# Gated cross-attention followed by a top-1 routed mixture-of-experts gated feed-forward

A Trainium2 kernel in raw Bass, and a series of changes to it. Each change is traced through the code, then its result is given.

The kernel normalises the input, runs masked cross-attention for four batches and adds the gated result to the residual in `x1`. It then normalises again, routes each token to one of eight experts, and scatters the rows with their token numbers into `slots`, grouped by expert. A loop over 15 tiles of 128 rows loads `xs`, transposes it, multiplies by the chosen expert's weights, forms `u` from a sigmoid gate, projects to `yb`, adds the row gathered into `x1g`, and scatters `res` to `out`. Each engine runs its own `step(s)`, which handles tiles `s + 2`, `s + 1`, `s` and `s - 1` at different stages, with two slots in most buffers. Semaphores counted once per tile, or 16 per transfer, order the engines and the DMAs.

## The inputs

The reference program's inputs, by name, type and shape:

~~~text
x: float32 [4, 256, 128]
ctx_2048: float32 [4, 256, 256]
mask_BxS2_fk1: float32 [4, 256]
g_xattn: float32 [1]
g_ffn: float32 [1]
L0_xattn_W_src: float32 [256, 256]
L0_xattn_b_src: float32 [256]
L0_xattn_W_tgt: float32 [128, 128]
L0_xattn_b_tgt: float32 [128]
L0_xattn_W_out: float32 [128, 256]
L0_xattn_b_out: float32 [128]
L0_ffn_router_w: float32 [128, 8]
L0_ffn_router_b: float32 [8]
L0_ffn_w1: float32 [8, 128, 1024]
L0_ffn_b1: float32 [8, 1024]
L0_ffn_w2: float32 [8, 512, 128]
L0_ffn_b2: float32 [8, 128]
~~~

## The kernel

This version passes the check below. Parts that the changes do not touch are left out, as marked.

~~~python
import concourse.bass as bass
from concourse import mybir
from contextlib import ExitStack
B, S, D, F = 4, 256, 128, 256
H, HD = 8, 16
HP = 32
G, HG = 2, 4
P = 128
N = B * S
NT = N // P
E, HID = 8, 512
ROUTED = NT + E - 1
HC = HID // P
PAY = D + 1
EPS = 1e-5
MASKED = -2.0 ** 100
NOWHERE = 4 * N
A_WK, A_BQK, A_MASK, A_GATES, A_END = 0, 512, 516, 524, 526
B_ID, B_WQ, B_RW, B_RB, B_TRI, B_THR, B_PRI, B_ROW, B_TILE, B_TROW = 0, 128, 384, 392, 400, 528, 592, 600, 616, 736
B_END = 751
C_WV, C_WOX, C_WOA, C_BV, C_BO, C_END = 0, 256, 384, 512, 640, 768
assert B_TROW + ROUTED == B_END
def build(nc, x, ctxT, mask3, pack_a, pack_b, pack_c, w1, b1, w2, b2, out):
    f32, f32r, bf16, i32 = mybir.dt.float32, mybir.dt.float32r, mybir.dt.bfloat16, mybir.dt.int32
    ALU, ACT, AX = mybir.AluOpType, mybir.ActivationFunctionType, mybir.AxisListType
    ds = bass.ds
    slots = nc.dram_tensor("slots", (E * N + P, PAY), f32).ap()
    x1_dram = nc.dram_tensor("x1_dram", (N, D), f32).ap()
    with ExitStack() as ctx:
        def sb(name, shape, dt=f32):
            return ctx.enter_context(nc.sbuf_tensor(name, shape, dt))
        def sem(name):
            return ctx.enter_context(nc.semaphore(name))
# ... lines 34 to 71 left out
        qbd = sb("qbd", [P, 2, G, HG, S])
        probs = sb("probs", [P, G, 2, HG, S])
        o_sb = sb("o_sb", [P, G * S])
        rec = sb("rec", [P, 4, HG])
        attn = sb("attn", [P, 2, G, HG * HD])
        attnT = sb("attnT", [P, S])
        bot = sb("bot", [P, D])
        pay = sb("pay", [P, NT, PAY])
        xn2T = sb("xn2T", [P, S])
        xb = sb("xb", [P, NT, D])
# ... lines 82 to 84 left out
        def carve(*shape):
            n = 1
            for d in shape:
                n *= d
            v = early[:, taken[0]:taken[0] + n]
            taken[0] += n
            return v.rearrange("p (a b) -> p a b", a=shape[0]) if len(shape) == 2 else v
        ctx_sb, maskkq, xn, x_sb = carve(2, N), carve(2, N), carve(NT, D), carve(NT, D)
        bmv, a_sb = carve(NT, D), carve(A_END)
        wk_sb = a_sb[:, A_WK:A_WK + 2 * G * P].rearrange("p (f o) -> p f o", f=2)
        bqk_sb = a_sb[:, A_BQK:A_BQK + 2 * G].rearrange("p (s g) -> p s g", s=2)
        assert taken[0] <= E * 2 * HID
        mask3b = probs[0:3, 0, 0, :, :].rearrange("p a b -> p (a b)")
        mask3t = q2[0:3, :, :, :].rearrange("p a b c -> p (a b c)")
        gsb, asb = k1[:, 0, :].rearrange("p (a b) -> p a b", a=2), k1[:, 1, :].rearrange("p (a b) -> p a b", a=2)
        sg, u = q1[:, 0, :].rearrange("p (a b) -> p a b", a=2), q1[:, 1, :].rearrange("p (a b) -> p a b", a=2)
        gT = xb[:, :, :].rearrange("p t d -> p (t d)").rearrange("p (a b) -> p a b", a=2)
        lg = sb("lg", [P, 2, E])
        lmax = sb("lmax", [P, 2])
        hit = sb("hit", [P, 2, E])
        key = sb("key", [P, 2, E])
        kmax = sb("kmax", [P, 2])
        onehot = sb("onehot", [P, NT, E], bf16)
        before = sb("before", [P, NT + 1, E], bf16)
        over = sb("over", [P, E, E])
        ntile = sb("ntile", [P, E])
# ... lines 111 to 113 left out
        posf = sb("posf", [P, 2])
        pos = sb("pos", [P, NT], i32)
        past = sb("past", [P, ROUTED, E])
        npast = sb("npast", [P, ROUTED])
        expert = sb("expert", [P, ROUTED], i32)
        skip = sb("skip", [P, E])
        skipped = sb("skipped", [P, ROUTED, E])
        rowsum = sb("rowsum", [P, ROUTED])
        rowplus = sb("rowplus", [P, ROUTED])
        first_row = sb("first_row", [P, ROUTED], i32)
        fill = sb("fill", [P, PAY])
        xs = sb("xs", [P, 2, PAY])
        ids = sb("ids", [P, ROUTED], i32)
        x1g = sb("x1g", [P, 2, D])
        xT = sb("xT", [P, 2, P])
        yb = sb("yb", [P, 2, D])
        res = sb("res", [P, 2, D])
        bank = [ctx.enter_context(nc.psum_tensor(f"bank{i}", [P, 512], f32)) for i in range(8)]
        x_in, ctx_in, mask_in, a_in, b_in, c_in = map(sem, "x_in ctx_in mask_in a_in b_in c_in".split())
        w1_in, w2_in, b1_in = map(sem, "w1_in w2_in b1_in".split())
        pool_set, chain, pchain, achain = map(sem, "pool_set dve_step pool_step act_step".split())
        mask3_rdy, mask_ps, mask_rdy, var_rdy, rstd_rdy, xn_rdy = map(
            sem, "mask3_rdy mask_ps mask_rdy var_rdy rstd_rdy xn_rdy".split())
        xnT_ps, xnT_rdy, kq_ps, kq_rdy, kqr_rdy, v_ps, v_rdy, bmv_rdy, tg_rdy, xb_rdy = map(
            sem, "xnT_ps xnT_rdy kq_ps kq_rdy kqr_rdy v_ps v_rdy bmv_rdy tg_rdy xb_rdy".split())
        s1_ps, max_rdy, mt_ps, q2_rdy, qbd_rdy, s2_ps, exp_rdy, av_ps, o_rdy = map(
            sem, "s1_ps max_rdy mt_ps q2_rdy qbd_rdy s2_ps exp_rdy av_ps o_rdy".split())
        sum_ps, attn_rdy, proj_ps, var2_rdy, rstd2_rdy, xn2_rdy, xn2T_ps, xn2T_rdy, lg_ps, lg_rdy, hot_rdy = map(
            sem, "sum_ps attn_rdy proj_ps var2_rdy rstd2_rdy xn2_rdy xn2T_ps xn2T_rdy lg_ps lg_rdy hot_rdy".split())
        rank_ps, pos_rdy, expert_rdy, row_rdy, filled, id_rdy, sent, b2t_rdy, x1_rdy, x1_out, maskcol_rdy, col_rdy = map(
            sem, "rank_ps pos_rdy expert_rdy row_rdy filled id_rdy sent b2t_rdy x1_rdy x1_out maskcol_rdy col_rdy".split())
        oT_ps, norm_rdy, aT_ps = map(sem, "oT_ps norm_rdy aT_ps".split())
        ids_rdy, yb_rdy = sem("ids_rdy"), sem("yb_rdy")
        x1g_in = [sem("x1g_in0"), sem("x1g_in1")]
        xs_in = [sem("xs_in0"), sem("xs_in1")]
        out_done = [sem("out_done0"), sem("out_done1")]
        xT_ps, xT_rdy, hg_ps, ha_ps, g_rdy, a_rdy, sg_rdy, u_rdy, gT_ps, gT_rdy, y_ps, fin_rdy = map(
            sem, "xT_ps xT_rdy hg_ps ha_ps g_rdy a_rdy sg_rdy u_rdy gT_ps gT_rdy y_ps fin_rdy".split())
        block = ctx.enter_context(nc.Block())
        first_steps, loop_steps, last_steps = range(-2, 3), 5, range(13, ROUTED + 1)
        def steps(eng, step):
            for s in first_steps:
                step(s, s % 2, s // 2)
            with eng.Fori(0, loop_steps) as it:
                step(it * 2 + 3, 1, it + 1)
                step(it * 2 + 4, 0, it + 2)
            for s in last_steps:
                step(s, s % 2, s // 2)
        def is_tile(i):
            return not isinstance(i, int) or 0 <= i < ROUTED
        def is_first(i):
            return isinstance(i, int) and i == 0
        def later(i, lag):
            return not isinstance(i, int) or i >= lag
        @block.sync
        def _(sp):
            sp.dma_start(x_sb, x.rearrange("(t p) d -> p t d", p=P)).then_inc(x_in, 16)
            for half in range(2):
                cols = slice(half * 512, half * 512 + 512)
                sp.dma_start(ctx_sb[:, :, cols], ctxT.rearrange("(f p) t -> p f t", p=P)[:, :, cols]).then_inc(ctx_in, 16)
            sp.dma_start(c_sb[:, :], pack_c).then_inc(c_in, 16)
            sp.dma_start(w1_sb[:, :].rearrange("p (e f) -> p e f", e=E), w1.rearrange("e p f -> p e f")).then_inc(w1_in, 16)
            sp.dma_start(w2_sb[:, :].rearrange("p (e c d) -> p e c d", e=E, c=HC),
                         w2.rearrange("e (c p) d -> p e c d", p=P)).then_inc(w2_in, 16)
            sp.wait_ge(v_rdy, NT)
            sp.wait_ge(kq_rdy, 8)
            sp.wait_ge(xb_rdy, 1)
            sp.dma_start(b1_sb[:, :], b1.rearrange("e f -> (e f)").partition_broadcast(P)).then_inc(b1_in, 16)
            sp.dma_start(b2_sb[:, :], b2.rearrange("e f -> (e f)").partition_broadcast(P)).then_inc(b1_in, 16)
            for b in range(B):
                sp.wait_ge(x1_rdy, b + 1)
                sp.dma_start(x1_dram[b * S:(b + 1) * S, :].rearrange("(t p) d -> p t d", p=P),
                             x1[:, 2 * b:2 * b + 2, :]).then_inc(x1_out, 16)
            sp.wait_ge(row_rdy, 1)
            sp.wait_ge(sent, 16 * NT)
            def load(i, par):
                r = sp.value_load(first_row[0:1, ds(i, 1)], min_val=0, max_val=E * N)
                if later(i, 2):
                    sp.wait_ge(xT_ps, i - 1)
                    sp.wait_ge(ids_rdy, i - 1)
                sp.dma_start(xs[:, par, :], slots[ds(r, P), :]).then_inc(xs_in[par], 16)
            load(0, 0)
            load(1, 1)
            def step(s, par, half):
                if is_tile(s + 2) and later(s, 0):
                    load(s + 2, par)
            steps(sp, step)
            for par in range(2):
                sp.wait_ge(out_done[par], 16 * ((ROUTED + 1 - par) // 2))
        @block.gpsimd
        def _(pool):
            nc.gpsimd.memset(ones_bf[:, :], 1.0).then_inc(pool_set, 1)
            nc.gpsimd.memset(half_neg[:, :], -0.5).then_inc(pool_set, 1)
            nc.gpsimd.memset(fill[:, 0:D], 0.0).then_inc(pool_set, 1)
            nc.gpsimd.iota(fill[:, D:PAY].bitcast(i32), pattern=[[0, 1]], base=NOWHERE,
                           channel_multiplier=0).then_inc(pool_set, 1)
            nc.gpsimd.iota(pay[:, :, D:PAY].bitcast(i32), pattern=[[P, NT], [0, 1]], base=0,
                           channel_multiplier=1).then_inc(id_rdy, 1)
            def inverse_roots(n0, n1, var, tmp, root, ready, value, done):
                pool.wait_ge(ready, value)
                nc.gpsimd.tensor_scalar(tmp[:, n0:n1], var[:, n0:n1, 1], EPS, None, ALU.add).then_inc(pchain, 1)
                pchained[0] += 1
                pool.wait_ge(pchain, pchained[0])
                nc.gpsimd.tensor_tensor(root[:, n0:n1], tmp[:, n0:n1], half_neg[:, n0:n1], ALU.pow).then_inc(done, 1)
            pchained = [0]
            pool.wait_ge(pool_set, 4)
            inverse_roots(0, NT, mv, veps, rstd, var_rdy, 1, rstd_rdy)
            nc.gpsimd.memset(negmax[:, :, :, :, :], 0.0).then_inc(pool_set, 1)
            nc.gpsimd.memset(vpad[:, :, :, HD:HD + 1], 1.0).then_inc(pool_set, 1)
            nc.gpsimd.memset(vpad[:, :, :, HD + 1:HP], 0.0).then_inc(pool_set, 1)
            nc.gpsimd.memset(qbd[:, :, :, :, :], 0.0).then_inc(pool_set, 1)
            nc.gpsimd.memset(before[:, 0, :], 0.0).then_inc(pool_set, 1)
            nc.gpsimd.memset(ones_f[:, :], 1.0).then_inc(pool_set, 1)
            pool.wait_ge(a_in, 16)
            nc.gpsimd.tensor_copy(maskcol_sb[:, :], a_sb[:, A_MASK:A_MASK + NT]).then_inc(maskcol_rdy, 1)
            pool.wait_ge(c_in, 16)
            pool.wait_ge(maskcol_rdy, 1)
            nc.gpsimd.tensor_tensor(bmv, bv_sb.unsqueeze(1).broadcast_to([P, NT, D]),
                                    maskcol_sb[:, :].unsqueeze(2).broadcast_to([P, NT, D]), ALU.mult).then_inc(bmv_rdy, 1)
            pool.wait_ge(tg_rdy, 1)
            nc.gpsimd.tensor_scalar(bot[:, :], bo_sb, tg[:, 0:1], None, ALU.mult).then_inc(pchain, 1)
            pchained[0] += 1
            pool.wait_ge(pchain, pchained[0])
            pool.wait_ge(x_in, 16)
            nc.gpsimd.tensor_tensor(xb[:, :, :], x_sb, bot[:, :].unsqueeze(1).broadcast_to([P, NT, D]), ALU.add).then_inc(xb_rdy, 1)
            pool.dma_start(slots.rearrange("(i p) d -> p i d", p=P),
                           fill[:, :].unsqueeze(1).broadcast_to([P, E * N // P + 1, PAY])).then_inc(filled, 16)
            pool.wait_ge(b_in, 16)
            nc.gpsimd.tensor_copy(tri_bf[:, :], b_sb[:, B_TRI:B_TRI + P]).then_inc(pool_set, 1)
            for b in range(B):
                inverse_roots(2 * b, 2 * b + 2, mv2, veps2, rstd2, var2_rdy, b + 1, rstd2_rdy)
                if b == 0:
                    pool.wait_ge(b1_in, 32)
                    nc.gpsimd.tensor_scalar(b2_sb[:, :], b2_sb[:, :], tg[:, 1:2], None, ALU.mult).then_inc(b2t_rdy, 1)
                    pool.wait_ge(filled, 16)
                    pool.wait_ge(id_rdy, 1)
                pool.wait_ge(pos_rdy, b + 1)
                for t in range(2 * b, 2 * b + 2):
                    pool.indirect_dma_start(out=slots, out_offset=bass.IndirectOffsetOnAxis(ap=pos[:, t:t + 1], axis=0),
                                            in_=pay[:, t, :], in_offset=None).then_inc(sent, 16)
            nc.gpsimd.memset(x1g[:, :, :], 0.0).then_inc(pchain, 1)
            pool.wait_ge(pchain, pchained[0] + 1)
            pool.wait_ge(x1_out, 16 * B)
            def step(s, par, half):
                i = s + 1
                if is_tile(i):
                    pool.wait_ge(xs_in[1 - par], 16 * (i // 2 + 1))
                    nc.gpsimd.tensor_copy(ids[:, i:i + 1], xs[:, 1 - par, D:PAY].bitcast(i32)).then_inc(ids_rdy, 1)
                    pool.wait_ge(ids_rdy, i + 1)
                    if later(i, 2):
                        pool.wait_ge(fin_rdy, i - 1)
                    pool.indirect_dma_start(out=x1g[:, 1 - par, :], out_offset=None, in_=x1_dram,
                                            in_offset=bass.IndirectOffsetOnAxis(ap=ids[:, i:i + 1], axis=0),
                                            bounds_check=N - 1, oob_is_err=False).then_inc(x1g_in[1 - par], 16)
                i = s - 1
                if is_tile(i):
                    pool.wait_ge(fin_rdy, i + 1)
                    pool.indirect_dma_start(out=out, out_offset=bass.IndirectOffsetOnAxis(ap=ids[:, i:i + 1], axis=0),
                                            in_=res[:, 1 - par, :], in_offset=None, bounds_check=N - 1,
                                            oob_is_err=False).then_inc(out_done[1 - par], 16)
            for s in range(-2, ROUTED + 1):
                step(s, s % 2, s // 2)
        @block.scalar
        def _(act):
            act.dma_start(m_sb[:, :], mask3).then_inc(mask_in, 16)
            act.dma_start(a_sb, pack_a).then_inc(a_in, 16)
            act.dma_start(b_sb[:, :], pack_b).then_inc(b_in, 16)
            act.wait_ge(pool_set, 1)
            nc.scalar.activation(warm[:, 0:1], ones_bf[0:1, 0:1], ACT.Exp).then_inc(achain, 1)
            for side in range(2):
                act.wait_ge(mask_ps, side + 1)
                for half in range(2):
                    nc.scalar.activation(maskkq[:, side, half * 512:half * 512 + 512], bank[4 + 2 * side + half][:, :],
                                         ACT.Copy).then_inc(mask_rdy, 1)
            for half in range(2):
                act.wait_ge(xnT_ps, half + 1)
                nc.scalar.activation(xnT[:, half * 512:half * 512 + 512], bank[half][:, :], ACT.Copy).then_inc(xnT_rdy, 1)
            act.wait_ge(a_in, 16)
            nc.scalar.activation(tg[:, :], a_sb[:, A_GATES:A_GATES + 2], ACT.Tanh).then_inc(tg_rdy, 1)
            for n, (side, g, half) in enumerate(BLOCKS):
                src, dst = ((k1, k1r), (q1, q1r))[side]
                act.wait_ge(kq_rdy, n + 1)
                nc.scalar.activation(dst[:, g, half * 512:half * 512 + 512], src[:, g, half * 512:half * 512 + 512],
                                     ACT.Copy).then_inc(kqr_rdy, 1)
            act.wait_ge(pool_set, 10)
            def spread_queries(b):
                act.wait_ge(q2_rdy, b + 1)
                if b >= 2:
                    act.wait_ge(s2_ps, 8 * (b - 1))
                for j in range(HG):
                    nc.scalar.activation(qbd[HP * j:HP * (j + 1), b % 2, :, j, :], q2[HP * j:HP * (j + 1), b % 2, :, :],
                                         ACT.Copy).then_inc(qbd_rdy, 1)
            def exponentials(b, g):
                if b >= 1:
                    act.wait_ge(av_ps, 2 * (b - 1) + g + 1)
                for n in range(4):
                    st, hf = n // 2, n % 2
                    m = 8 * b + 4 * g + n
                    act.wait_ge(s2_ps, m + 1)
                    nc.scalar.activation(probs[:, g, st, 2 * hf:2 * hf + 2, :].rearrange("p j t -> p (j t)"),
                                         bank[4 + m % 2][:, :], ACT.Exp, scale=HD ** -0.5).then_inc(exp_rdy, 1)
            for b in range(B + 1):
# ... lines 316 to 318 left out
                if b >= 1:
                    act.wait_ge(aT_ps, b)
                    if b >= 2:
                        act.wait_ge(proj_ps, b - 1)
                    nc.scalar.activation(attnT[:, :], bank[7][:, 0:S], ACT.Copy).then_inc(attn_rdy, 1)
                if b < B:
                    exponentials(b, 1)
                    act.wait_ge(av_ps, 2 * b + 2)
                    if b >= 1:
                        act.wait_ge(oT_ps, b)
                    nc.scalar.activation(o_sb[:, :], bank[6][:, :], ACT.Copy).then_inc(o_rdy, 1)
                if b == B - 1:
                    nc.scalar.activation(warm[:, 1:2], ones_bf[0:1, 0:1], ACT.Sigmoid).then_inc(achain, 1)
                if b >= 1:
                    act.wait_ge(xn2T_ps, b)
                    nc.scalar.activation(xn2T[:, :], bank[7][:, 256:512], ACT.Copy).then_inc(xn2T_rdy, 1)
            def step(s, par, half):
                i = s + 1
                if is_tile(i):
                    act.wait_ge(g_rdy, i + 1)
                    if later(i, 2):
                        act.wait_ge(u_rdy, i - 1)
                    nc.scalar.activation(sg[:, 1 - par, :], gsb[:, 1 - par, :], ACT.Sigmoid).then_inc(sg_rdy, 1)
                i = s + 2
                if is_tile(i):
                    act.wait_ge(xT_ps, i + 1)
                    if later(i, 2):
                        act.wait_ge(ha_ps, i - 1)
                    nc.scalar.activation(xT[:, par, :], bank[4][:, 0:P], ACT.Copy).then_inc(xT_rdy, 1)
                i = s
                if is_tile(i):
                    act.wait_ge(gT_ps, i + 1)
                    if later(i, 2):
                        act.wait_ge(y_ps, i - 1)
                    nc.scalar.activation(gT[:, par, :], bank[5][:, :], ACT.Copy).then_inc(gT_rdy, 1)
            steps(act, step)
        @block.vector
        def _(dve):
            linked = [0]
            def link(ins):
                ins.then_inc(chain, 1)
                linked[0] += 1
                dve.wait_ge(chain, linked[0])
# ... lines 362 to 380 left out
            def keys_queries(n):
                side, g, half = BLOCKS[n]
                cols = slice(half * 512, half * 512 + 512)
                dve.wait_ge(kq_ps, n + 1)
                nc.vector.scalar_tensor_tensor((k1, q1)[side][:, g, cols], bank[KQ_BANK[n]][:, :],
                                               bqk_sb[:, 1 - side, g:g + 1], maskkq[:, side, cols],
                                               ALU.add, ALU.mult).then_inc(kq_rdy, 1)
            def values():
                dve.wait_ge(bmv_rdy, 1)
                for t in range(NT):
                    dve.wait_ge(v_ps, t // 4 + 1)
                    nc.vector.scalar_tensor_tensor(vpad[:, t, :, 0:HD],
                                                   bank[V_BANK[t // 4]][:, t % 4 * D:t % 4 * D + D].rearrange("p (h d) -> p h d", h=H),
                                                   maskcol_sb[:, t:t + 1], bmv[:, t, :].rearrange("p (h d) -> p h d", h=H),
                                                   ALU.mult, ALU.add).then_inc(v_rdy, 1)
            def maxima(b, g):
                if b >= 2 and g == 0:
                    dve.wait_ge(mt_ps, b - 1)
                for j in range(HG):
                    dve.wait_ge(s1_ps, (2 * b + g) * HG + j + 1)
                    nc.vector.tensor_reduce(negmax[:, b % 2, g, :, HP * j + HD], bank[j][:, :].rearrange("p (t s) -> p t s", t=2),
                                            AX.X, ALU.max, negate=True).then_inc(max_rdy, 1)
            def normalise(b):
                dve.wait_ge(oT_ps, b + 1)
                o = bank[7][:, :].rearrange("p (n j c) -> p n j c", n=4, j=HG)
                link(nc.vector.reciprocal(rec[:, :, :], o[:, :, :, HD]))
                if b >= 1:
                    dve.wait_ge(aT_ps, b)
                for g in range(G):
                    nc.vector.tensor_tensor(attn[:, :, g, :].rearrange("p t (j d) -> p t j d", j=HG),
                                            o[:, 2 * g:2 * g + 2, :, 0:HD],
                                            rec[:, 2 * g:2 * g + 2, :].unsqueeze(3).broadcast_to([P, 2, HG, HD]),
                                            ALU.mult).then_inc(norm_rdy, 1)
            def residual(b):
                dve.wait_ge(proj_ps, b + 1)
                dve.wait_ge(xb_rdy, 1)
                nc.vector.scalar_tensor_tensor(x1[:, 2 * b:2 * b + 2, :],
                                               bank[7][:, 0:2 * D].rearrange("p (t d) -> p t d", t=2), tg[:, 0:1],
                                               xb[:, 2 * b:2 * b + 2, :], ALU.mult, ALU.add).then_inc(x1_rdy, 1)
                dve.wait_ge(x1_rdy, b + 1)
                nc.vector.bn_stats(stats2[:, 2 * b, :], x1[:, 2 * b, :]).then_inc(chain, 1)
                linked[0] += 1
                link(nc.vector.bn_stats(stats2[:, 2 * b + 1, :], x1[:, 2 * b + 1, :]))
                nc.vector.bn_aggr(mv2[:, 2 * b, :], stats2[:, 2 * b, :])
                nc.vector.bn_aggr(mv2[:, 2 * b + 1, :], stats2[:, 2 * b + 1, :]).then_inc(var2_rdy, 1)
            def second_norm(b):
                dve.wait_ge(var2_rdy, b + 1)
                dve.wait_ge(rstd2_rdy, b + 1)
                for t in range(2 * b, 2 * b + 2):
                    nc.vector.tensor_scalar(pay[:, t, 0:D], x1[:, t, :], mv2[:, t, 0:1], rstd2[:, t:t + 1],
                                            ALU.subtract, ALU.mult).then_inc(xn2_rdy, 1)
            def route(b):
                dve.wait_ge(lg_ps, b + 1)
                nc.vector.tensor_tensor(lg[:, :, :], bank[7][:, 0:2 * E].rearrange("p (t e) -> p t e", t=2),
                                        rb_sb[:, :].unsqueeze(1).broadcast_to([P, 2, E]), ALU.add).then_inc(lg_rdy, 1)
                dve.wait_ge(lg_rdy, b + 1)
                link(nc.vector.tensor_reduce(lmax[:, :], lg[:, :, :], AX.X, ALU.max))
                link(nc.vector.tensor_tensor(hit[:, :, :], lg[:, :, :], lmax[:, :].unsqueeze(2).broadcast_to([P, 2, E]), ALU.is_equal))
                link(nc.vector.tensor_tensor(key[:, :, :], hit[:, :, :],
                                             b_sb[:, B_PRI:B_PRI + E].unsqueeze(1).broadcast_to([P, 2, E]), ALU.mult))
                link(nc.vector.tensor_reduce(kmax[:, :], key[:, :, :], AX.X, ALU.max))
                nc.vector.tensor_tensor(onehot[:, 2 * b:2 * b + 2, :], key[:, :, :],
                                        kmax[:, :].unsqueeze(2).broadcast_to([P, 2, E]), ALU.is_equal).then_inc(hot_rdy, 1)
            def places(b):
                dve.wait_ge(hot_rdy, b + 1)
                for t in range(2 * b, 2 * b + 2):
                    nc.vector.tensor_tensor(before[:, t + 1, :], before[:, t, :], onehot[:, t, :], ALU.add).then_inc(col_rdy, 1)
                    dve.wait_ge(col_rdy, t + 1)
                dve.wait_ge(rank_ps, b + 1)
                link(nc.vector.tensor_tensor(place[:, :, :], bank[7][:, 32:32 + 2 * E].rearrange("p (t e) -> p t e", t=2),
                                             b_sb[:, B_ROW:B_ROW + 2 * E].rearrange("p (t e) -> p t e", t=2), ALU.add))
                link(nc.vector.tensor_tensor(placed[:, :, :], place[:, :, :], onehot[:, 2 * b:2 * b + 2, :], ALU.mult))
                link(nc.vector.tensor_reduce(posf[:, :], placed[:, :, :], AX.X, ALU.add))
                nc.vector.tensor_copy(pos[:, 2 * b:2 * b + 2], posf[:, :]).then_inc(pos_rdy, 1)
# ... lines 455 to 492 left out
            link(nc.vector.tensor_tensor_scan(ends[:, :], ones_f[:, :], ntile[:, :], 0.0, ALU.mult, ALU.add))
            link(nc.vector.tensor_tensor(past[:, :, :], ends[:, :].unsqueeze(1).broadcast_to([P, ROUTED, E]),
                                         b_sb[:, B_TILE:B_TROW].rearrange("p (i e) -> p i e", i=ROUTED), ALU.is_le))
            link(nc.vector.tensor_tensor(skipped[:, :, :], past[:, :, :], skip[:, :].unsqueeze(1).broadcast_to([P, ROUTED, E]),
                                         ALU.mult))
            link(nc.vector.tensor_reduce(rowsum[:, :], skipped[:, :, :], AX.X, ALU.add))
            link(nc.vector.tensor_tensor(rowplus[:, :], rowsum[:, :], b_sb[:, B_TROW:B_END], ALU.add))
            nc.vector.tensor_scalar(first_row[:, :], rowplus[:, :], float(E * N), None, ALU.min).then_inc(row_rdy, 1)
            link(nc.vector.tensor_reduce(npast[:, :], past[:, :, :], AX.X, ALU.add))
            nc.vector.tensor_scalar(expert[:, :], npast[:, :], float(E - 1), None, ALU.min).then_inc(expert_rdy, 1)
            dve.wait_ge(expert_rdy, 1)
            dve.wait_ge(b2t_rdy, 1)
            def step(s, par, half):
                i = s + 1
                if is_tile(i):
                    if is_first(i):
                        dve.wait_ge(b1_in, 32)
                    e = dve.value_load(expert[0:1, ds(i, 1)], min_val=0, max_val=E - 1)
                    dve.wait_ge(hg_ps, i + 1)
                    nc.vector.tensor_tensor(gsb[:, 1 - par, :], bank[4 - 2 * par - 2][:, :],
                                            b1_sb[:, ds(e * (2 * HID) + HID, HID)], ALU.add).then_inc(g_rdy, 1)
                    dve.wait_ge(ha_ps, i + 1)
                    nc.vector.tensor_tensor(asb[:, 1 - par, :], bank[4 - 2 * par - 1][:, :],
                                            b1_sb[:, ds(e * (2 * HID), HID)], ALU.add).then_inc(a_rdy, 1)
                    dve.wait_ge(a_rdy, i + 1)
                    dve.wait_ge(sg_rdy, i + 1)
                    if later(i, 2):
                        dve.wait_ge(gT_ps, i - 1)
                    nc.vector.tensor_tensor(u[:, 1 - par, :], asb[:, 1 - par, :], sg[:, 1 - par, :], ALU.mult).then_inc(u_rdy, 1)
                i = s - 1
                if is_tile(i):
                    e = dve.value_load(expert[0:1, ds(i, 1)], min_val=0, max_val=E - 1)
                    dve.wait_ge(y_ps, i + 1)
                    nc.vector.scalar_tensor_tensor(yb[:, 1 - par, :], bank[6 + 1 - par][:, 0:D], tg[:, 1:2],
                                                   b2_sb[:, ds(e * D, D)], ALU.mult, ALU.add).then_inc(yb_rdy, 1)
                    pair = i // 2 if isinstance(i, int) else half - (1 - par)
                    dve.wait_ge(x1g_in[1 - par], 16 * (pair + 1))
                    if later(i, 2):
                        dve.wait_ge(out_done[1 - par], 16 * pair)
                    dve.wait_ge(yb_rdy, i + 1)
                    nc.vector.tensor_tensor(res[:, 1 - par, :], yb[:, 1 - par, :], x1g[:, 1 - par, :],
                                            ALU.add).then_inc(fin_rdy, 1)
            steps(dve, step)
        @block.tensor
        def _(pe):
            pe.wait_ge(pool_set, 1)
            for n in range(24):
                nc.tensor.matmul(bank[0][:, 0:P], ones_bf[:, :], ones_bf[:, :], start=True, stop=True)
            pe.wait_ge(mask3_rdy, 1)
            for side in range(2):
                for half in range(2):
                    mm = nc.tensor.matmul(bank[4 + 2 * side + half][:, :], sel3_sb[:, side, :],
                                          mask3b[:, half * 512:half * 512 + 512], start=True, stop=True)
                mm.then_inc(mask_ps, 1)
            def project(n):
                side, g, half = BLOCKS[n]
                cols = slice(half * 512, half * 512 + 512)
                if side == 0:
                    for f in range(2):
                        mm = nc.tensor.matmul(bank[KQ_BANK[n]][:, :], wk_sb[:, f, g * P:(g + 1) * P], ctx_sb[:, f, cols],
                                              start=f == 0, stop=f == 1)
                else:
                    mm = nc.tensor.matmul(bank[KQ_BANK[n]][:, :], wq_sb[:, g * P:(g + 1) * P], xnT[:, cols], start=True, stop=True)
                mm.then_inc(kq_ps, 1)
            pe.wait_ge(a_in, 16)
# ... lines 558 to 564 left out
            for t in range(NT):
                pe.wait_ge(xn_rdy, t + 1)
                mm = nc.tensor.transpose(bank[t // 4][:, t % 4 * P:t % 4 * P + P], xn[:, t, :], ident)
                if t % 4 == 3:
                    mm.then_inc(xnT_ps, 1)
# ... lines 570 to 576 left out
            def project_values():
                pe.wait_ge(c_in, 16)
                pe.wait_ge(kq_rdy, 6)
                for t in range(NT):
                    for f in range(2):
                        mm = nc.tensor.matmul(bank[V_BANK[t // 4]][:, t % 4 * D:t % 4 * D + D], ctx_sb[:, f, t * P:(t + 1) * P],
                                              wv_sb[:, f, :], start=f == 0, stop=f == 1)
                    if t % 4 == 3:
                        mm.then_inc(v_ps, 1)
# ... lines 586 to 597 left out
            def transpose_max(b):
                pe.wait_ge(max_rdy, 2 * HG * (b + 1))
                if b >= 2:
                    pe.wait_ge(pos_rdy, b - 1)
                for g in range(G):
                    for tt in range(2):
                        c = (2 * g + tt) * P
                        mm = nc.tensor.transpose(bank[7][:, c:c + P], negmax[:, b % 2, g, tt, :], ident)
                mm.then_inc(mt_ps, 1)
            def scores(b, g):
                pe.wait_ge(qbd_rdy, HG * (b + 1))
                for n in range(4):
                    st, hf = n // 2, n % 2
                    m = 8 * b + 4 * g + n
                    if m >= 2:
                        pe.wait_ge(exp_rdy, m - 1)
                    k0 = b * S + st * P
                    nc.tensor.matmul(bank[4 + m % 2][:, :], k1[:, g, k0:k0 + P],
                                     qbd[:, b % 2, g, 2 * hf:2 * hf + 2, :].rearrange("p j t -> p (j t)"),
                                     start=True, stop=True).then_inc(s2_ps, 1)
            def values(b, g):
                if g == 0 and b >= 1:
                    pe.wait_ge(o_rdy, b)
                for st in range(2):
                    pe.wait_ge(exp_rdy, 8 * b + 4 * g + 2 * st + 2)
                    for j in range(HG):
                        mm = nc.tensor.matmul(bank[6][HP * j:HP * (j + 1), g * S:(g + 1) * S], vpad[:, 2 * b + st, HG * g + j, :],
                                              probs[:, g, st, j, :], start=st == 0, stop=st == 1)
                mm.then_inc(av_ps, 1)
            def transpose_output(b):
                pe.wait_ge(o_rdy, b + 1)
                for n in range(4):
                    mm = nc.tensor.transpose(bank[7][:, n * P:(n + 1) * P], o_sb[:, n * P:(n + 1) * P], ident)
                mm.then_inc(oT_ps, 1)
            def transpose_attention(b):
                pe.wait_ge(norm_rdy, 2 * (b + 1))
                for tt in range(2):
                    mm = nc.tensor.transpose(bank[7][:, tt * P:(tt + 1) * P], attn[:, tt, :, :].rearrange("p g c -> p (g c)"), ident)
                mm.then_inc(aT_ps, 1)
            def output_projection(b):
                pe.wait_ge(attn_rdy, b + 1)
                for tt in range(2):
                    t0 = b * S + tt * P
                    o = bank[7][:, tt * D:(tt + 1) * D]
                    nc.tensor.matmul(o, xnT[:, t0:t0 + P], wox_sb, start=True, stop=False)
                    mm = nc.tensor.matmul(o, attnT[:, tt * P:(tt + 1) * P], woa_sb, start=False, stop=True)
                mm.then_inc(proj_ps, 1)
            def transpose_norm(b):
                pe.wait_ge(xn2_rdy, 2 * (b + 1))
                for tt in range(2):
                    mm = nc.tensor.transpose(bank[7][:, 256 + tt * P:256 + tt * P + P], pay[:, 2 * b + tt, 0:D], ident)
                mm.then_inc(xn2T_ps, 1)
            def router(b):
                pe.wait_ge(xn2T_rdy, b + 1)
                for tt in range(2):
                    mm = nc.tensor.matmul(bank[7][:, tt * E:(tt + 1) * E], xn2T[:, tt * P:(tt + 1) * P], rw_sb,
                                          start=True, stop=True)
                mm.then_inc(lg_ps, 1)
            def ranks(b):
                pe.wait_ge(hot_rdy, b + 1)
                pe.wait_ge(pool_set, 11)
                r = bank[7][:, 32:32 + 2 * E].rearrange("p (t e) -> p t e", t=2)
                nc.tensor.matmul(r, tri_bf[:, :], onehot[:, 2 * b:2 * b + 2, :], start=True, stop=False)
                pe.wait_ge(col_rdy, 2 * b + 1)
                mm = nc.tensor.matmul(r, ones_bf[:, :], before[:, 2 * b:2 * b + 2, :], start=False, stop=True)
                if b == B - 1:
                    pe.wait_ge(col_rdy, NT)
                    mm = nc.tensor.matmul(bank[0][:, 0:E], ones_bf[:, :], before[:, NT, :], start=True, stop=True)
                mm.then_inc(rank_ps, 1)
            pe.wait_ge(kqr_rdy, 6)
# ... lines 668 to 693 left out
                    scores_for_max(b + 2, [0])
                if b >= 1:
                    transpose_norm(b - 1)
                if b + 2 < B:
                    scores_for_max(b + 2, [1])
                if b >= 1:
                    router(b - 1)
                    ranks(b - 1)
            def step(s, par, half):
                i = s + 1
                if is_tile(i):
                    if is_first(i):
                        pe.wait_ge(w1_in, 16)
                        pe.wait_ge(expert_rdy, 1)
                    e = pe.value_load(expert[0:1, ds(i, 1)], min_val=0, max_val=E - 1)
                    pe.wait_ge(xT_rdy, i + 1)
                    if later(i, 2):
                        pe.wait_ge(a_rdy, i - 1)
                    nc.tensor.matmul(bank[2 * (1 - par)][:, :], xT[:, 1 - par, :], w1_sb[:, ds(e * (2 * HID) + HID, HID)],
                                     start=True, stop=True).then_inc(hg_ps, 1)
                    nc.tensor.matmul(bank[2 * (1 - par) + 1][:, :], xT[:, 1 - par, :], w1_sb[:, ds(e * (2 * HID), HID)],
                                     start=True, stop=True).then_inc(ha_ps, 1)
                i = s + 2
                if is_tile(i):
                    pe.wait_ge(xs_in[par], 16 * (half + 2))
                    if later(i, 1):
                        pe.wait_ge(xT_rdy, i)
                    nc.tensor.transpose(bank[4][:, 0:P], xs[:, par, 0:D], ident).then_inc(xT_ps, 1)
                i = s
                if is_tile(i):
                    pe.wait_ge(u_rdy, i + 1)
                    if later(i, 1):
                        pe.wait_ge(gT_rdy, i)
                    for c in range(HC):
                        mm = nc.tensor.transpose(bank[5][:, c * P:(c + 1) * P], u[:, par, c * P:(c + 1) * P], ident)
                    mm.then_inc(gT_ps, 1)
                i = s - 1
                if is_tile(i):
                    if is_first(i):
                        pe.wait_ge(w2_in, 16)
                    e = pe.value_load(expert[0:1, ds(i, 1)], min_val=0, max_val=E - 1)
                    pe.wait_ge(gT_rdy, i + 1)
                    if later(i, 2):
                        pe.wait_ge(fin_rdy, i - 1)
                    for c in range(HC):
                        mm = nc.tensor.matmul(bank[6 + 1 - par][:, 0:D], gT[:, 1 - par, c * P:(c + 1) * P],
                                              w2_sb[:, ds(e * (HC * D) + c * D, D)], start=c == 0, stop=c == HC - 1)
                    mm.then_inc(y_ps, 1)
            steps(pe, step)
BLOCKS = [(0, 0, 0), (0, 1, 0), (0, 0, 1), (0, 1, 1), (1, 0, 0), (1, 1, 0), (1, 0, 1), (1, 1, 1)]
KQ_BANK = [2, 3, 4, 5, 6, 7, 4, 5]
V_BANK = [6, 7]
def pad_heads(a):
    import numpy as np
    a = a.reshape(a.shape[:-1] + (H, HD))
    return np.concatenate([a, np.zeros(a.shape[:-1] + (HP - HD,), a.dtype)], -1).reshape(a.shape[:-2] + (H * HP,))
def shape_constants():
    import numpy as np
    f = np.float32
    c = np.zeros((P, B_END - B_TRI), f)
    o = -B_TRI
    c[:, o + B_TRI:o + B_TRI + P] = np.triu(np.ones((P, P), f), 1)
    c[:, o + B_THR:o + B_THR + E * E] = np.tile(np.arange(E) * P, E)
    c[:, o + B_PRI:o + B_PRI + E] = E - np.arange(E)
    c[:, o + B_ROW:o + B_ROW + 2 * E] = np.tile(np.arange(E) * N, 2)
    c[:, o + B_TILE:o + B_TROW] = np.repeat(np.arange(ROUTED), E)
    c[:, o + B_TROW:o + B_END] = np.arange(ROUTED) * P
    row = np.arange(P) % HP
    sel3 = np.zeros((3, 2, P), f)
# ... lines 763 to 768 left out
def kernel(x, ctx_2048, mask_BxS2_fk1, g_xattn, g_ffn, L0_xattn_W_src, L0_xattn_b_src, L0_xattn_W_tgt, L0_xattn_b_tgt,
# ... lines 770 to 782 left out
    def by_rows(m):
        return m.reshape(-1, P, m.shape[1]).transpose(1, 0, 2).reshape(P, -1)
    def on_all(v):
        return np.broadcast_to(v, (P, v.size))
# ... lines 787 to 800 left out
    args = [nc.dram_tensor(k, v.shape, mybir.dt.from_np(v.dtype), kind="ExternalInput").ap() for k, v in arrays.items()]
    out = nc.dram_tensor("out_0", (N, D), mybir.dt.float32, kind="ExternalOutput").ap()
# ... lines 803 to 806 left out
~~~

## The check

Each version is built for the chip and then run in the instruction-level simulator with its race detector on. The run must end, and the outputs must be finite and agree with the reference within bounds. A version can fail by a data race (a PSUM bank conflict among them), a semaphore race, a deadlock, NaN or inf, wrong values, a read of memory that it has not written, or a refusal by the build. The simulator fills memory that was never written with NaN and refuses most reads of bytes that still belong to an earlier tile.

## Change 1, to the kernel above

~~~diff
--- before.py
+++ after.py
@@ -342,9 +342,15 @@
                 i = s + 2
                 if is_tile(i):
                     act.wait_ge(xT_ps, i + 1)
-                    if later(i, 2):
+                    if i >= 2:
                         act.wait_ge(ha_ps, i - 1)
-                    nc.scalar.activation(xT[:, par, :], bank[4][:, 0:P], ACT.Copy).then_inc(xT_rdy, 1)
+                    nc.scalar.activation(xT[:, i % 2, :], bank[4][:, 0:P], ACT.Copy).then_inc(xT_rdy, 1)
+                i = s + 1
+                if is_tile(i):
+                    act.wait_ge(g_rdy, i + 1)
+                    if i >= 2:
+                        act.wait_ge(u_rdy, i - 1)
+                    nc.scalar.activation(sg[:, i % 2, :], gsb[:, i % 2, :], ACT.Sigmoid).then_inc(sg_rdy, 1)
                 i = s
                 if is_tile(i):
                     act.wait_ge(gT_ps, i + 1)
~~~

The scalar engine's `step` gains a sigmoid block for `i = s + 1` after the `xT` copy, and the `xT` copy now uses `i >= 2` and `i % 2`. Two things are to be checked: whether `i >= 2` and `i % 2` are valid for the `i` that `Fori` supplies, and whether `sg_rdy` reaching `i + 1` means `sg` for tile `i` is final.

`first_steps` is `range(-2, 3)`, where `s` is a Python integer and `i >= 2` and `i % 2` are plain arithmetic. In the `Fori` body, `step(it * 2 + 3, 1, it + 1)` gives the `xT` copy `i = it * 2 + 5`, odd with `par` 1; the other call gives an even `i` with `par` 0. All these values exceed 2, so, if the loop value accepts both operators, slot and wait match what `par` and `later` name.

The printed `step` already opens with a sigmoid block for `i = s + 1`, and the added block repeats it. At `s = -1` both write `sg[:, 0, :]`, a view of `q1`. Between them stand the `xT` copy and waits for `xT_ps` at 2 and `g_rdy` at 1. PE and DVE raise these counts without waiting for the first sigmoid, so no wait orders the second write of `q1` after it: a data race.

That overwrite alone stores equal values on a chip. One tile later the doubled count does harm: `dve.wait_ge(sg_rdy, i + 1)` asks for 2, which tile 0 supplies alone, before `sg[:, 1, :]` is written.

Verdict: it fails with a data race.

Result: the version failed with a data race.

~~~text
RaceCondition: Single-core race (core 0)
WRITE(q1) without proper synchronization with prior op WRITE(q1) which is Activation instruction #82, but this WRITE is only synchronized with Activation instructions through #81.
Prior Instruction I-613 : ACT Activation wait:S[g_rdy]>=1 out=[dt.float32@q1_set:[[2048, 128], [1, 512]]] in=[dt.float32@k1_set:[[2048, 128], [1, 512]], 0, 1, 0] func=ActivationFunctionType.Sigmoid  update:S[sg_rdy]++1
Current Instruction I-617 : ACT Activation wait:S[g_rdy]>=1 out=[dt.float32@q1_set:[[2048, 128], [1, 512]]] in=[dt.float32@k1_set:[[2048, 128], [1, 512]], 0, 1, 0] func=ActivationFunctionType.Sigmoid  update:S[sg_rdy]++1
~~~

## Change 2, to the kernel above

~~~diff
--- before.py
+++ after.py
@@ -98,6 +98,7 @@
         mask3t = q2[0:3, :, :, :].rearrange("p a b c -> p (a b c)")
         gsb, asb = k1[:, 0, :].rearrange("p (a b) -> p a b", a=2), k1[:, 1, :].rearrange("p (a b) -> p a b", a=2)
         sg, u = q1[:, 0, :].rearrange("p (a b) -> p a b", a=2), q1[:, 1, :].rearrange("p (a b) -> p a b", a=2)
+        x1g = probs[:, :, :, :, :].rearrange("p g s j t -> p (g s j t)")[:, 0:ROUTED * D]
         gT = xb[:, :, :].rearrange("p t d -> p (t d)").rearrange("p (a b) -> p a b", a=2)
         lg = sb("lg", [P, 2, E])
         lmax = sb("lmax", [P, 2])
@@ -124,7 +125,6 @@
         fill = sb("fill", [P, PAY])
         xs = sb("xs", [P, 2, PAY])
         ids = sb("ids", [P, ROUTED], i32)
-        x1g = sb("x1g", [P, 2, D])
         xT = sb("xT", [P, 2, P])
         yb = sb("yb", [P, 2, D])
         res = sb("res", [P, 2, D])
@@ -143,7 +143,7 @@
         rank_ps, pos_rdy, expert_rdy, row_rdy, filled, id_rdy, sent, b2t_rdy, x1_rdy, x1_out, maskcol_rdy, col_rdy = map(
             sem, "rank_ps pos_rdy expert_rdy row_rdy filled id_rdy sent b2t_rdy x1_rdy x1_out maskcol_rdy col_rdy".split())
         oT_ps, norm_rdy, aT_ps = map(sem, "oT_ps norm_rdy aT_ps".split())
-        ids_rdy, yb_rdy = sem("ids_rdy"), sem("yb_rdy")
+        ids_rdy, yb_rdy, x1g_clear = map(sem, "ids_rdy yb_rdy x1g_clear".split())
         x1g_in = [sem("x1g_in0"), sem("x1g_in1")]
         xs_in = [sem("xs_in0"), sem("xs_in1")]
         out_done = [sem("out_done0"), sem("out_done1")]
@@ -247,32 +247,30 @@
                     nc.gpsimd.tensor_scalar(b2_sb[:, :], b2_sb[:, :], tg[:, 1:2], None, ALU.mult).then_inc(b2t_rdy, 1)
                     pool.wait_ge(filled, 16)
                     pool.wait_ge(id_rdy, 1)
+                if b == B - 1:
+                    pool.wait_ge(av_ps, 2 * B)
+                    nc.gpsimd.memset(x1g[:, :], 0.0).then_inc(x1g_clear, 1)
                 pool.wait_ge(pos_rdy, b + 1)
                 for t in range(2 * b, 2 * b + 2):
                     pool.indirect_dma_start(out=slots, out_offset=bass.IndirectOffsetOnAxis(ap=pos[:, t:t + 1], axis=0),
                                             in_=pay[:, t, :], in_offset=None).then_inc(sent, 16)
-            nc.gpsimd.memset(x1g[:, :, :], 0.0).then_inc(pchain, 1)
-            pool.wait_ge(pchain, pchained[0] + 1)
             pool.wait_ge(x1_out, 16 * B)
-            def step(s, par, half):
-                i = s + 1
-                if is_tile(i):
-                    pool.wait_ge(xs_in[1 - par], 16 * (i // 2 + 1))
-                    nc.gpsimd.tensor_copy(ids[:, i:i + 1], xs[:, 1 - par, D:PAY].bitcast(i32)).then_inc(ids_rdy, 1)
+            pool.wait_ge(x1g_clear, 1)
+            def step(s):
+                i = s + 2
+                if is_tile(i):
                     pool.wait_ge(ids_rdy, i + 1)
-                    if later(i, 2):
-                        pool.wait_ge(fin_rdy, i - 1)
-                    pool.indirect_dma_start(out=x1g[:, 1 - par, :], out_offset=None, in_=x1_dram,
+                    pool.indirect_dma_start(out=x1g[:, i * D:(i + 1) * D], out_offset=None, in_=x1_dram,
                                             in_offset=bass.IndirectOffsetOnAxis(ap=ids[:, i:i + 1], axis=0),
-                                            bounds_check=N - 1, oob_is_err=False).then_inc(x1g_in[1 - par], 16)
+                                            bounds_check=N - 1, oob_is_err=False).then_inc(x1g_in[i % 2], 16)
                 i = s - 1
                 if is_tile(i):
                     pool.wait_ge(fin_rdy, i + 1)
                     pool.indirect_dma_start(out=out, out_offset=bass.IndirectOffsetOnAxis(ap=ids[:, i:i + 1], axis=0),
-                                            in_=res[:, 1 - par, :], in_offset=None, bounds_check=N - 1,
-                                            oob_is_err=False).then_inc(out_done[1 - par], 16)
+                                            in_=res[:, i % 2, :], in_offset=None, bounds_check=N - 1,
+                                            oob_is_err=False).then_inc(out_done[i % 2], 16)
             for s in range(-2, ROUTED + 1):
-                step(s, s % 2, s // 2)
+                step(s)
         @block.scalar
         def _(act):
             act.dma_start(m_sb[:, :], mask3).then_inc(mask_in, 16)
@@ -503,6 +501,10 @@
             dve.wait_ge(expert_rdy, 1)
             dve.wait_ge(b2t_rdy, 1)
             def step(s, par, half):
+                i = s + 2
+                if is_tile(i):
+                    dve.wait_ge(xs_in[par], 16 * (half + 2))
+                    nc.vector.tensor_copy(ids[:, ds(i, 1)], xs[:, par, D:PAY].bitcast(i32)).then_inc(ids_rdy, 1)
                 i = s + 1
                 if is_tile(i):
                     if is_first(i):
@@ -530,7 +532,7 @@
                     if later(i, 2):
                         dve.wait_ge(out_done[1 - par], 16 * pair)
                     dve.wait_ge(yb_rdy, i + 1)
-                    nc.vector.tensor_tensor(res[:, 1 - par, :], yb[:, 1 - par, :], x1g[:, 1 - par, :],
+                    nc.vector.tensor_tensor(res[:, 1 - par, :], yb[:, 1 - par, :], x1g[:, ds(i * D, D)],
                                             ALU.add).then_inc(fin_rdy, 1)
             steps(dve, step)
         @block.tensor
~~~

`x1g` becomes a view of `probs` with a slot per tile, its gathers are issued earlier, and the vector engine fills `ids`. Two things are to be checked: whether every access to `probs` as probabilities has finished before the memset of `x1g`, and whether `x1g_in` reaching `16 * (pair + 1)` proves that the gather of that very tile has landed.

`values(b, g)` reads `probs` behind its `exp_rdy` waits and raises `av_ps` once. With four batches and two groups the total is 8, the `2 * B` that `pool.wait_ge(av_ps, 2 * B)` asks for. The `mask3b` matmuls read the same buffer earlier in PE's order, and the view needs 15 × 128 = 1920 of 4096 floats. The memset is ordered behind the probabilities.

Pool gathers tile `s + 2`: tile 0 at `s = -2` and tile 2 at `s = 0`. Its first `pool.wait_ge(fin_rdy, i + 1)` comes at `s = 1`. Tile 2's gather needs only `ids_rdy` at 3, which DVE raises in its step 0, while DVE waits for `x1g_in[0]` at 16, for tile 0, in its step 1. Both gathers can be in flight then, each adding 16 to `x1g_in[0]`.

The Trainium skill's page "DMA: Bandwidth & Descriptors" says 16 engines post +1 independently, and that a later DMA's early completions can fill an earlier one's count. Ten from tile 0 and six from tile 2 make 16. Separate slots protect the bytes, but the wait does not identify its gather: a semaphore race.

Verdict: it fails with a semaphore race.

Result: the version failed with a semaphore race.

~~~text
SemaphoreRace: DVE (I-1101) waits for semaphore $167 x1g_in0 >= 16, which can be met by Pool (I-292) (incremented it to 16) and also by Pool (I-300) (incremented it to 32): on hardware the wait may pass after either.
~~~

## Change 3, to the kernel above

~~~diff
--- before.py
+++ after.py
@@ -143,7 +143,7 @@
         rank_ps, pos_rdy, expert_rdy, row_rdy, filled, id_rdy, sent, b2t_rdy, x1_rdy, x1_out, maskcol_rdy, col_rdy = map(
             sem, "rank_ps pos_rdy expert_rdy row_rdy filled id_rdy sent b2t_rdy x1_rdy x1_out maskcol_rdy col_rdy".split())
         oT_ps, norm_rdy, aT_ps = map(sem, "oT_ps norm_rdy aT_ps".split())
-        ids_rdy, yb_rdy = sem("ids_rdy"), sem("yb_rdy")
+        ids_rdy, yb_rdy, x1g_clear = map(sem, "ids_rdy yb_rdy x1g_clear".split())
         x1g_in = [sem("x1g_in0"), sem("x1g_in1")]
         xs_in = [sem("xs_in0"), sem("xs_in1")]
         out_done = [sem("out_done0"), sem("out_done1")]
@@ -222,6 +222,7 @@
             nc.gpsimd.memset(vpad[:, :, :, HD:HD + 1], 1.0).then_inc(pool_set, 1)
             nc.gpsimd.memset(vpad[:, :, :, HD + 1:HP], 0.0).then_inc(pool_set, 1)
             nc.gpsimd.memset(qbd[:, :, :, :, :], 0.0).then_inc(pool_set, 1)
+            nc.gpsimd.memset(x1g[:, :, :], 0.0).then_inc(x1g_clear, 1)
             nc.gpsimd.memset(before[:, 0, :], 0.0).then_inc(pool_set, 1)
             nc.gpsimd.memset(ones_f[:, :], 1.0).then_inc(pool_set, 1)
             pool.wait_ge(a_in, 16)
@@ -251,28 +252,23 @@
                 for t in range(2 * b, 2 * b + 2):
                     pool.indirect_dma_start(out=slots, out_offset=bass.IndirectOffsetOnAxis(ap=pos[:, t:t + 1], axis=0),
                                             in_=pay[:, t, :], in_offset=None).then_inc(sent, 16)
-            nc.gpsimd.memset(x1g[:, :, :], 0.0).then_inc(pchain, 1)
-            pool.wait_ge(pchain, pchained[0] + 1)
             pool.wait_ge(x1_out, 16 * B)
-            def step(s, par, half):
-                i = s + 1
-                if is_tile(i):
-                    pool.wait_ge(xs_in[1 - par], 16 * (i // 2 + 1))
-                    nc.gpsimd.tensor_copy(ids[:, i:i + 1], xs[:, 1 - par, D:PAY].bitcast(i32)).then_inc(ids_rdy, 1)
-                    pool.wait_ge(ids_rdy, i + 1)
-                    if later(i, 2):
-                        pool.wait_ge(fin_rdy, i - 1)
-                    pool.indirect_dma_start(out=x1g[:, 1 - par, :], out_offset=None, in_=x1_dram,
-                                            in_offset=bass.IndirectOffsetOnAxis(ap=ids[:, i:i + 1], axis=0),
-                                            bounds_check=N - 1, oob_is_err=False).then_inc(x1g_in[1 - par], 16)
+            pool.wait_ge(x1g_clear, 1)
+            def step(s):
                 i = s - 1
                 if is_tile(i):
                     pool.wait_ge(fin_rdy, i + 1)
                     pool.indirect_dma_start(out=out, out_offset=bass.IndirectOffsetOnAxis(ap=ids[:, i:i + 1], axis=0),
-                                            in_=res[:, 1 - par, :], in_offset=None, bounds_check=N - 1,
-                                            oob_is_err=False).then_inc(out_done[1 - par], 16)
+                                            in_=res[:, i % 2, :], in_offset=None, bounds_check=N - 1,
+                                            oob_is_err=False).then_inc(out_done[i % 2], 16)
+                i = s + 1
+                if is_tile(i):
+                    pool.wait_ge(ids_rdy, i + 1)
+                    pool.indirect_dma_start(out=x1g[:, i % 2, :], out_offset=None, in_=x1_dram,
+                                            in_offset=bass.IndirectOffsetOnAxis(ap=ids[:, i:i + 1], axis=0),
+                                            bounds_check=N - 1, oob_is_err=False).then_inc(x1g_in[i % 2], 16)
             for s in range(-2, ROUTED + 1):
-                step(s, s % 2, s // 2)
+                step(s)
         @block.scalar
         def _(act):
             act.dma_start(m_sb[:, :], mask3).then_inc(mask_in, 16)
@@ -503,6 +499,10 @@
             dve.wait_ge(expert_rdy, 1)
             dve.wait_ge(b2t_rdy, 1)
             def step(s, par, half):
+                i = s + 2
+                if is_tile(i):
+                    dve.wait_ge(xs_in[par], 16 * (half + 2))
+                    nc.vector.tensor_copy(ids[:, ds(i, 1)], xs[:, par, D:PAY].bitcast(i32)).then_inc(ids_rdy, 1)
                 i = s + 1
                 if is_tile(i):
                     if is_first(i):
~~~

The memset of `x1g` moves to the start, the vector engine copies `ids` one step earlier, and the gpsimd `step` scatters before it gathers. Two things are to be checked: whether each gather into `x1g[:, i % 2, :]` is issued only after tile `i - 2` has been read, and whether `load` refills `xs` only after the `ids` copy and the transpose have read it.

In gpsimd `step(s)` the scatter of tile `s - 1` comes first, behind `pool.wait_ge(fin_rdy, i + 1)`, a count of `s`. The gather of tile `s + 1` follows, into the slot that tile `s - 1` used. `fin_rdy` counts the additions into `res`, which read `x1g`, so a count of `s` covers tiles 0 to `s - 1`. DVE's `x1g_in` wait for tile `s - 1` has then passed too, so no two gathers share that semaphore in flight. Tiles 0 and 1 stand behind `pool.wait_ge(x1g_clear, 1)`, and the memset is its only increment.

`load(i, par)` for `i` of 2 or more waits for `xT_ps` and `ids_rdy` at `i - 1`. Those are the counts left by the transpose and the `ids` copy of tile `i - 2`, which read columns `0:D` and `D:PAY` of `xs`. The copy's `16 * (half + 2)` is 16 for tiles 0 and 1 and 32 for tile 2, matching load number `i // 2 + 1`. DVE's copy in step `s` depends through that load on PE and DVE step `s - 2`, so the earlier copy closes no circle.

Verdict: it passes the check.

Result: the version passed the check.

## Change 4, on top of change 3

~~~diff
--- before.py
+++ after.py
@@ -150,11 +150,11 @@
         xT_ps, xT_rdy, hg_ps, ha_ps, g_rdy, a_rdy, sg_rdy, u_rdy, gT_ps, gT_rdy, y_ps, fin_rdy = map(
             sem, "xT_ps xT_rdy hg_ps ha_ps g_rdy a_rdy sg_rdy u_rdy gT_ps gT_rdy y_ps fin_rdy".split())
         block = ctx.enter_context(nc.Block())
-        first_steps, loop_steps, last_steps = range(-2, 3), 5, range(13, ROUTED + 1)
+        first_steps, loop_steps, last_steps = range(-2, ROUTED+1), 0, []
         def steps(eng, step):
             for s in first_steps:
                 step(s, s % 2, s // 2)
-            with eng.Fori(0, loop_steps) as it:
+            for it in []:
                 step(it * 2 + 3, 1, it + 1)
                 step(it * 2 + 4, 0, it + 2)
             for s in last_steps:
@@ -186,18 +186,14 @@
                              x1[:, 2 * b:2 * b + 2, :]).then_inc(x1_out, 16)
             sp.wait_ge(row_rdy, 1)
             sp.wait_ge(sent, 16 * NT)
-            def load(i, par):
+            def load(i):
                 r = sp.value_load(first_row[0:1, ds(i, 1)], min_val=0, max_val=E * N)
-                if later(i, 2):
+                if i >= 2:
                     sp.wait_ge(xT_ps, i - 1)
                     sp.wait_ge(ids_rdy, i - 1)
-                sp.dma_start(xs[:, par, :], slots[ds(r, P), :]).then_inc(xs_in[par], 16)
-            load(0, 0)
-            load(1, 1)
-            def step(s, par, half):
-                if is_tile(s + 2) and later(s, 0):
-                    load(s + 2, par)
-            steps(sp, step)
+                sp.dma_start(xs[:, i % 2, :], slots[ds(r, P), :]).then_inc(xs_in[i % 2], 16)
+            for i in range(ROUTED):
+                load(i)
             for par in range(2):
                 sp.wait_ge(out_done[par], 16 * ((ROUTED + 1 - par) // 2))
         @block.gpsimd
@@ -329,18 +325,18 @@
                     act.wait_ge(xn2T_ps, b)
                     nc.scalar.activation(xn2T[:, :], bank[7][:, 256:512], ACT.Copy).then_inc(xn2T_rdy, 1)
             def step(s, par, half):
+                i = s + 2
+                if is_tile(i):
+                    act.wait_ge(xT_ps, i + 1)
+                    if later(i, 2):
+                        act.wait_ge(ha_ps, i - 1)
+                    nc.scalar.activation(xT[:, par, :], bank[4][:, 0:P], ACT.Copy).then_inc(xT_rdy, 1)
                 i = s + 1
                 if is_tile(i):
                     act.wait_ge(g_rdy, i + 1)
                     if later(i, 2):
                         act.wait_ge(u_rdy, i - 1)
                     nc.scalar.activation(sg[:, 1 - par, :], gsb[:, 1 - par, :], ACT.Sigmoid).then_inc(sg_rdy, 1)
-                i = s + 2
-                if is_tile(i):
-                    act.wait_ge(xT_ps, i + 1)
-                    if later(i, 2):
-                        act.wait_ge(ha_ps, i - 1)
-                    nc.scalar.activation(xT[:, par, :], bank[4][:, 0:P], ACT.Copy).then_inc(xT_rdy, 1)
                 i = s
                 if is_tile(i):
                     act.wait_ge(gT_ps, i + 1)
@@ -700,6 +696,12 @@
                     router(b - 1)
                     ranks(b - 1)
             def step(s, par, half):
+                i = s + 2
+                if is_tile(i):
+                    pe.wait_ge(xs_in[par], 16 * (half + 2))
+                    if later(i, 1):
+                        pe.wait_ge(xT_rdy, i)
+                    nc.tensor.transpose(bank[4][:, 0:P], xs[:, par, 0:D], ident).then_inc(xT_ps, 1)
                 i = s + 1
                 if is_tile(i):
                     if is_first(i):
@@ -713,12 +715,6 @@
                                      start=True, stop=True).then_inc(hg_ps, 1)
                     nc.tensor.matmul(bank[2 * (1 - par) + 1][:, :], xT[:, 1 - par, :], w1_sb[:, ds(e * (2 * HID), HID)],
                                      start=True, stop=True).then_inc(ha_ps, 1)
-                i = s + 2
-                if is_tile(i):
-                    pe.wait_ge(xs_in[par], 16 * (half + 2))
-                    if later(i, 1):
-                        pe.wait_ge(xT_rdy, i)
-                    nc.tensor.transpose(bank[4][:, 0:P], xs[:, par, 0:D], ident).then_inc(xT_ps, 1)
                 i = s
                 if is_tile(i):
                     pe.wait_ge(u_rdy, i + 1)
~~~

The tile loop is fully unrolled, `load` runs as a plain loop, and the scalar and tensor engines handle tile `s + 2` before tile `s + 1`. Two things are to be checked: whether the reordered waits on `xT_ps`, `xT_rdy`, `ha_ps` and `g_rdy` form no cycle, and whether `load` refills `xs[:, i % 2, :]` only after both readers of tile `i - 2` have finished.

In step `s`, PE's transpose of tile `s + 2` waits for `xT_rdy` at `s + 2`, ACT's copy in step `s - 1`. ACT's copy waits for `xT_ps` at `s + 3`, PE's first item of step `s`, and `ha_ps` at `s + 1`, from PE step `s - 1`. PE's matmuls of tile `s + 1` need `xT_rdy` at `s + 2` and `a_rdy` at `s`, both from earlier steps. ACT's sigmoid needs `g_rdy` at `s + 2`, which DVE raises after the first of those matmuls. Every wait points to an earlier step or an earlier item, so there is no cycle. `ha_ps` covers both matmuls' reads of `xT`: the Trainium skill's page "TensorE: Matmul & The Clock Gate" says matmuls end in program order.

`load(i)` issues the same 15 loads in the same order. From `i = 2` it waits for `xT_ps` and `ids_rdy` at `i - 1`, raised by the two readers of tile `i - 2`: PE's transpose and DVE's `ids` copy, both in step `i - 4`. Those readers wait for `16 * (half + 2)`, load number `i // 2 + 1`, for their own `i`, on `xs_in[par]`. Each refill of `xs` follows both reads.

Verdict: it passes the check.

Result: the version passed the check.

## Change 5, on top of change 3

~~~diff
--- before.py
+++ after.py
@@ -248,6 +248,9 @@
                     nc.gpsimd.tensor_scalar(b2_sb[:, :], b2_sb[:, :], tg[:, 1:2], None, ALU.mult).then_inc(b2t_rdy, 1)
                     pool.wait_ge(filled, 16)
                     pool.wait_ge(id_rdy, 1)
+                if b == B - 1:
+                    pool.wait_ge(av_ps, 2 * B)
+                    nc.gpsimd.memset(x1g[:, :], 0.0).then_inc(x1g_clear, 1)
                 pool.wait_ge(pos_rdy, b + 1)
                 for t in range(2 * b, 2 * b + 2):
                     pool.indirect_dma_start(out=slots, out_offset=bass.IndirectOffsetOnAxis(ap=pos[:, t:t + 1], axis=0),
~~~

A second memset of `x1g`, also incrementing `x1g_clear`, is added in the last batch of the gpsimd loop behind a wait on `av_ps`. Two things are to be checked: whether `av_ps` can reach `2 * B` without any later gpsimd instruction, and whether `pool.wait_ge(x1g_clear, 1)` orders both memsets before the first gather into `x1g`.

At `b = 3` the added lines stand after `inverse_roots`, which waits for `var2_rdy` at 4. DVE raises that in `residual(3)` behind `proj_ps` at 4, and the chain back through `attn_rdy`, `aT_ps`, `norm_rdy`, `oT_ps` and `o_rdy` passes `act.wait_ge(av_ps, 2 * b + 2)`, a count of 8. So `av_ps` already holds 8 when Pool asks for it, and no later gpsimd instruction is needed.

`x1g_clear` now receives two increments: one from the memset near the start and one from the memset at `b = 3`. `pool.wait_ge(x1g_clear, 1)` is met by the first. The gather of tile 0 at `s = -1` then waits only for `ids_rdy` at 1 and writes `x1g[:, 0, :]`, which the second memset also writes. The waits on `pos_rdy` and `x1_out` follow DVE and SP work, not that memset.

The Trainium skill's "GPSIMD Engine Reference" says consecutive Pool instructions are no barrier between the Q7 cores; completion gates only what waits on the instruction's semaphore. No line waits for `x1g_clear` at 2, so zeros and gathered rows are written to `x1g` unordered: a data race.

Verdict: it fails with a data race.

Result: the version failed with a data race.

~~~text
RaceCondition: Single-core race (core 0)
WRITE(x1g) without proper synchronization with prior op WRITE(x1g) which is Pool instruction #41, but this WRITE is only synchronized with Pool instructions through #40. The current op is SDMA packets on SWDGE queue 0 (qPoolDynamic) engines 0,1,2,3,4,5,6,7,8,9,10,11,12,13,14,15 (#9 on engine 0).
Prior Instruction I-280 :  PL Memset wait:S[av_ps]>=8 out=[dt.float32@x1g_set:[[256, 128], [1, 256]]] mode=Const constant=0  update:S[x1g_clear]++1
Current Instruction I-293 :  PL DMACopy out=[dt.float32@x1g_set:[[256, 128], [1, 128]]] in=[dt.float32@x1_dram_set:[[128, 1024], [1, 128]], dt.int32@ids_set:[[15, 128], [1, 1]], R[Pool_val_1023_291]] queue=qPoolDynamic mode=Copy oob_is_err=False cce_op=AluOpType.bypass single_packet=False ant_dge_precooked=False  update:S[x1g_in0]+=16
~~~
